# A change to a kernel

A Trainium2 kernel in raw Bass. Each change is traced through the code before it is run; then its result is given, and at the end why.

## The inputs

From the reference program:

~~~python
kernel_name = 'mk_seq_postln_d1_jaxref_r8_3904c6'
_drawn_inputs = setup_inputs
def setup_inputs(seed: int=0):
    np.random.seed(seed)
    _w = jnp.asarray
    def _L0_attn_setup():
        import jax, jax.numpy as jnp
        import numpy as np
        D_MODEL, N_HEADS, BATCH, SEQ = (128, 16, 2, 256)
        def get_freqs(seq, n_dim):
            inv_freq = 1.0 / 10000.0 ** (jnp.arange(0, n_dim, 2, dtype=jnp.float32) / n_dim)
            pos = jnp.arange(seq, dtype=jnp.float32)
            return pos[:, None] * inv_freq[None, :]
        def rope(x, freq):
            cos = jnp.cos(freq)[None, :, None, :]
            sin = jnp.sin(freq)[None, :, None, :]
            x1, x2 = (x[..., ::2], x[..., 1::2])
            r1 = x1 * cos - x2 * sin
            r2 = x1 * sin + x2 * cos
            return jnp.stack([r1, r2], axis=-1).reshape(x.shape)
        key = jax.random.key(seed)
        ks = jax.random.split(key, 5)
        w_scale = 0.01
        return {'x': jax.random.normal(ks[0], (BATCH, SEQ, D_MODEL), dtype=jnp.float32), 'qw': jax.random.normal(ks[1], (D_MODEL, D_MODEL), dtype=jnp.float32) * w_scale, 'kw': jax.random.normal(ks[2], (D_MODEL, D_MODEL), dtype=jnp.float32) * w_scale, 'vw': jax.random.normal(ks[3], (D_MODEL, D_MODEL), dtype=jnp.float32) * w_scale, 'ow': jax.random.normal(ks[4], (D_MODEL, D_MODEL), dtype=jnp.float32) * w_scale}
    _L0_attn_in = _L0_attn_setup()
    def _L0_ffn_setup():
        import jax, jax.numpy as jnp
        import numpy as np
        B, S, D, F, E, K = (4, 256, 128, 512, 4, 2)
        key = jax.random.key(seed)
        k = jax.random.split(key, 6)
        x = jax.random.normal(k[0], (B, S, D), jnp.float32)
        router_w = jax.random.normal(k[1], (D, E), jnp.float32) * D ** (-0.5)
        router_b = jnp.zeros((E,), jnp.float32)
        w1 = jax.random.normal(k[2], (E, D, F), jnp.float32) * 0.02
        w3 = jax.random.normal(k[3], (E, D, F), jnp.float32) * 0.02
        w2 = jax.random.normal(k[4], (E, F, D), jnp.float32) * 0.02
        return {'x': x, 'router_w': router_w, 'router_b': router_b, 'w1': w1, 'w3': w3, 'w2': w2}
    _L0_ffn_in = _L0_ffn_setup()
    _d = {'L0_attn_x': _L0_attn_in['x'], 'L0_attn_qw': _L0_attn_in['qw'], 'L0_attn_kw': _L0_attn_in['kw'], 'L0_attn_vw': _L0_attn_in['vw'], 'L0_attn_ow': _L0_attn_in['ow'], 'L0_ffn_router_w': _L0_ffn_in['router_w'], 'L0_ffn_router_b': _L0_ffn_in['router_b'], 'L0_ffn_w1': _L0_ffn_in['w1'], 'L0_ffn_w3': _L0_ffn_in['w3'], 'L0_ffn_w2': _L0_ffn_in['w2']}
    _x0 = _d['L0_attn_x']
    _d['L0_attn_x'] = jax.random.normal(jax.random.fold_in(jax.random.key(seed), 1), (2, 1024, 128), dtype=_x0.dtype)
    del _x0
    return _d
def setup_inputs(seed=0):
    import zlib
    import numpy as np
    out = dict(_drawn_inputs(seed))
    spreads = {'L0_ffn_router_b': (0.0, 0.8)}
    factors = {'L0_attn_qw': 8.0,
     'L0_attn_kw': 8.0,
     'L0_attn_vw': 8.0,
     'L0_attn_ow': 8.0,
     'L0_ffn_router_w': 8.0,
     'L0_ffn_w1': 6.408,
     'L0_ffn_w3': 6.392,
     'L0_ffn_w2': 6.372}
    for name, (base, spread) in spreads.items():
        noise = np.random.default_rng([zlib.crc32(name.encode()), seed]).standard_normal(out[name].shape)
        drawn = base * np.exp(spread * noise) if base else spread * noise
        out[name] = jnp.asarray(drawn.astype(out[name].dtype))
    for name, factor in factors.items():
        out[name] = (out[name] * factor).astype(out[name].dtype)
    return out
~~~

## The kernel

This version passes the check below. Parts that the changes do not touch are left out, as marked.

~~~python
from contextlib import ExitStack
import numpy as np
import concourse.bass as bass
from concourse import mybir
F32 = mybir.dt.float32
F32R = mybir.dt.float32r
BF16 = mybir.dt.bfloat16
ALU = mybir.AluOpType
ACT = mybir.ActivationFunctionType
AX = mybir.AxisListType
P = 128
B, S, D = 2, 1024, 128
H = 16
DH = D // H
E, F = 4, 512
T = B * S
EPS = 1e-5
GH = 4
QD = P // GH
NG = H // GH
GROUPS = B * NG
CH = 512
NC = S // CH
CHUNKS = T // CH
TI = CH // P
NB = CH // QD
KT = S // P
QROWS = 3 * DH + 2
KROWS = 3 * DH
MASKED = -1e30
FT = F // P
UNITS = E * FT
S_UNITS = [(0, j, 0) for j in range(CH // QD)]
S_UNITS += [(1, j, half) for j in range(CH // QD, S // QD) for half in range(2)]
T_UNITS = [(c, kt, h) for c in range(NC) for kt in range(TI * (c + 1)) for h in range(GH)]
NS = len(S_UNITS)
NT = len(T_UNITS)
SEG_S = [sum(u[0] == c for u in S_UNITS) for c in range(NC)]
SEG_T = [sum(u[0] == c for u in T_UNITS) for c in range(NC)]
NPV = NT // GH
SB = 3
TB = 3
HB = 4
PB = 3
C_STEPS = 14
C_FROM, C_EVERY = 6, 3
PROJ_FIRST = 6
PROJ_AT = (4, 9, 13)
S_LATE, S_EARLY = 0, 2
# ... lines 50 to 54 left out
    def s_work(units):
        return sum(60 + min(CH, QD * (j + 1) - half * CH) for _, j, half in units)
    def t_work(units):
        return sum(60 + CH - P * max(0, kt - TI * c) for (c, kt, _), _ in units)
# ... lines 59 to 100 left out
PROLOGUE = stage_plan(True, False)
STEADY = stage_plan(True, True)
LAST = stage_plan(False, True)
SMALL_0 = sum(x[0] in ("MROWS", "NORM") for x in PROLOGUE)
SMALL = sum(x[0] in ("MROWS", "NORM") for x in STEADY)
PIECE = 3 * E * F // (GROUPS - 2)
assert NS % SB == 0 and NT % TB == 0 and NPV % PB == 0
W2_LAG = 3
EO_STEP = FT + W2_LAG
TR_STEP = EO_STEP + 1
Y_STEP = TR_STEP + 1
VAR_STEP = Y_STEP + UNITS - FT
RSTD_STEP = VAR_STEP + 1
Z_STEP = VAR_STEP + 2
HEAD = Z_STEP + 1 - UNITS
assert HEAD + C_STEPS <= HEAD + UNITS and Y_STEP + UNITS > Z_STEP
def transformer_block(nc, x_tok, x_feat, qw, kw, vw, ow, router_w, router_b, w_all,
# ... lines 118 to 120 left out
    with ctx:
        def sb(name, shape, dt=F32):
            return ctx.enter_context(nc.sbuf_tensor(name, shape, dt))
        def sem(name):
            return ctx.enter_context(nc.semaphore(name))
        bank = [ctx.enter_context(nc.psum_tensor(f"bank{i}", [P, CH], F32)) for i in range(8)]
        s_bank, t_bank, o_bank, small_bank = bank[0:3], bank[3:6], bank[6], bank[7]
        q_dram = nc.dram_tensor("q_scratch", (B * H, QROWS, S), F32).ap()
        k_dram = nc.dram_tensor("k_scratch", (B * H, QD, S), F32).ap()
        cos_sb, sin_sb = sb("cos_sb", [P, S]), sb("sin_sb", [P, S])
        ident = sb("ident", [P, P])
        mask_f = sb("mask_f", [P, QD])
        ident_b, mask_b = sb("ident_b", [P, P], BF16), sb("mask_b", [P, QD], BF16)
        tri = sb("tri", [P, 2, E * E])
        wqk = sb("wqk", [P, 4, D])
        wv, wo = sb("wv", [P, D]), sb("wo", [P, D])
        rw, rb = sb("rw", [P, E]), sb("rb", [P, E])
        xT = sb("xT", [P, T])
        x_res = sb("x_res", [P, T // P, D])
        w_raw = sb("w_raw", [P, PIECE])
        w_hi, w_lo = sb("w_hi", [P, 3 * E * F], F32R), sb("w_lo", [P, 3 * E * F], F32R)
        by_cos, by_sin = sb("by_cos", [P, 2, CH]), sb("by_sin", [P, 2, CH])
        roped = sb("roped", [P, 2, CH])
        rope_hi, rope_lo = sb("rope_hi", [P, 2, CH]), sb("rope_lo", [P, 2, CH])
        q_op = [sb(f"q_op{u}", [P, S // QD, GH, QD], F32R) for u in range(2)]
        k_op = [sb(f"k_op{u}", [P, S], F32R) for u in range(2)]
        v_op = [sb(f"v_op{u}", [P, KT, GH, QD]) for u in range(2)]
        num = sb("num", [P, PB, GH, CH])
        maxima = sb("maxima", [P, 2, S // QD])
        neg_max = [sb(f"neg_max{c}", [P, 2 * CH // QD]) for c in range(NC)]
        max_rows = [sb(f"max_rows{c}", [2 * CH // QD, P]) for c in range(NC)]
        o_sb = [sb(f"o_sb{c}", [P, CH]) for c in range(NC)]
        rden = sb("rden", [P, TI, GH])
        merged = sb("merged", [P, GROUPS + 1, S // P, QD])
        v_tok = sb("v_tok", [P, T // P, D])
        mg_w, mg_t, x1_w, x1_tw = (sb(n, [P, CH]) for n in ("mg_w", "mg_t", "x1_w", "x1_tw"))
        resid = sb("resid", [P, CH])
        x1 = xT[:, :].rearrange("p (t d) -> p t d", d=D)
        flat = [q_op[u][:, :, :, :].rearrange("p j h q -> p (j h q)") for u in range(2)]
        x1_hi, x1_lo = flat[0][:, 0:T], flat[0][:, T:2 * T]
        stats, mv = sb("stats", [P, TI, 6]), sb("mv", [P, TI, 2])
        veps, rstd, minus_half = sb("veps", [P, TI]), sb("rstd", [P, TI]), sb("minus_half", [P, TI])
        logits = sb("logits", [P, TI, E])
        gt, ge = sb("gt", [P, TI, E, E]), sb("ge", [P, TI, E, E])
        rank, chosen = sb("rank", [P, TI, E]), sb("chosen", [P, TI, E])
        top, gate_w, second = sb("top", [P, TI]), sb("gate_w", [P, TI, E]), sb("second", [P, TI])
        gates = sb("gates", [P, T // P, E])
        hid_hi, hid_lo = (flat[1][:, i * HB * CH:(i + 1) * HB * CH].rearrange("p (n t) -> p n t", n=HB)
                          for i in range(2))
        hid, silu_sb, eo_sb = num[:, 0, :, :], num[:, 1, 0:2, :], num[:, 1, 2:4, :]
        y_sb, z_sb = (num[:, 2, i, :].rearrange("p (i d) -> p i d", i=TI) for i in range(2))
        ld_proj, ld_v, ld_tab, ld_res, ld_small = (sem(n) for n in (
            "ld_proj", "ld_v", "ld_tab", "ld_res", "ld_small"))
        ld_x = [sem(f"ld_x{ch}") for ch in range(CHUNKS)]
        ld_w = sem("ld_w")
        zeros_stored = sem("zeros_stored")
        ops_filled = sem("ops_filled")
        q_loaded = [[sem(f"q_loaded{u}{c}") for c in range(NC)] for u in range(2)]
        k_loaded = [[sem(f"k_loaded{u}{c}") for c in range(NC)] for u in range(2)]
        v_laid = [sem(f"v_laid{u}") for u in range(2)]
        rot_ready, proj_ready, turned, roped_ready, hi_ready, lo_ready = (sem(n) for n in (
            "rot_ready", "proj_ready", "turned", "roped_ready", "hi_ready", "lo_ready"))
        hilo_stored = [sem(f"hilo_stored{i}") for i in range(2)]
        v_proj, v_cleared, v_copied = (sem(n) for n in ("v_proj", "v_cleared", "v_copied"))
        s_ready, s_reduced = sem("s_ready"), sem("s_reduced")
        t_ready, t_exped = sem("t_ready"), sem("t_exped")
        masked, pv_done, o_copied = sem("masked"), sem("pv_done"), sem("o_copied")
        max_split, small_ready, small_read = sem("max_split"), sem("small_ready"), sem("small_read")
        rows_loaded = [sem(f"rows_loaded{c}") for c in range(NC)]
        dve_step, dve_turn, pool_turn = sem("dve_step"), sem("dve_turn"), sem("pool_turn")
        w_split, w_hi_done, small_cast = sem("w_split"), sem("w_hi_done"), sem("small_cast")
        c_mg, c_mgt, c_mgs, c_y, c_var, c_rstd, c_x1, c_x1t, c_hi, c_log, c_lo, c_tanh, c_store, c_top = (
            sem(n) for n in ("c_mg", "c_mgt", "c_mgs", "c_y", "c_var", "c_rstd", "c_x1", "c_x1t",
                             "c_hi", "c_log", "c_lo", "c_tanh", "c_store", "c_top"))
        c_done = sem("c_done")
        f_ab, f_silu, f_hid, f_hi, f_lo, f_eo, f_tr, f_y = (sem(n) for n in (
            "f_ab", "f_silu", "f_hid", "f_hi", "f_lo", "f_eo", "f_tr", "f_y"))
        f_w2 = sem("f_w2")
        c_step, f_step = sem("c_step"), sem("f_step")
        f_var, f_rstd, f_z = sem("f_var"), sem("f_rstd"), sem("f_z")
        out_stored = sem("out_stored")
        block = ctx.enter_context(nc.Block())
        @block.sync
        def _(sp):
            sp.sem_inc(out_stored, 16)
            for w, i in ((qw, 0), (kw, 2)):
                sp.dma_start(wqk[:, i, :], w).then_inc(ld_proj, 16)
            for ch in range(CHUNKS):
                sp.dma_start(xT[:, ch * CH:(ch + 1) * CH], x_feat[:, ch * CH:(ch + 1) * CH]).then_inc(ld_x[ch], 16)
                if ch == 0:
                    sp.dma_start(cos_sb[:, :], cos_t).then_inc(ld_tab, 16)
                    sp.dma_start(sin_sb[:, :], sin_t).then_inc(ld_tab, 16)
                    sp.dma_start(wv[:, :], vw).then_inc(ld_v, 16)
            for dst, src in ((ident[:, :], ident_d), (mask_f[:, :], mask_d)):
                sp.dma_start(dst, src).then_inc(ld_small, 16)
            sp.wait_ge(ops_filled, 1)
            sp.dma_start(q_dram[:, KROWS:QROWS, :],
                         flat[0][0:B * H * 2, 0:S].bitcast(F32))\
                .then_inc(zeros_stored, 16)
            sp.wait_ge(ops_filled, 2)
            for b in range(B):
                sp.dma_start(k_dram[b * H:(b + 1) * H, KROWS:QD, :], k_op[0][:, :].bitcast(F32))\
                    .then_inc(zeros_stored, 16)
            def load_q(n, u, c):
                for h in range(GH):
                    sp.dma_start(q_op[u][h * QD:h * QD + QROWS, c * NB:(c + 1) * NB, h, :].bitcast(F32),
                                 q_dram[bass.ds(n * GH + h, 1), :, c * CH:(c + 1) * CH]
                                 .rearrange("g r t -> (g r) t")).then_inc(q_loaded[u][c], 16)
            def load_k(n, u, c):
                sp.dma_start(k_op[u][:, c * CH:(c + 1) * CH].bitcast(F32),
                             k_dram[bass.ds(n * GH, GH), :, c * CH:(c + 1) * CH]
                             .rearrange("g r t -> (g r) t")).then_inc(k_loaded[u][c], 16)
            def store(n):
                ch, is_k = divmod(n, 2)
                b, c = divmod(ch, NC)
                cols = slice(c * CH, (c + 1) * CH)
                heads = slice(b * H, (b + 1) * H)
                dram = k_dram if is_k else q_dram
                hi_at, lo_at = ((0, 2), 1) if is_k else ((0, 1), 2)
                sp.wait_ge(hi_ready, n + 1)
                for r in hi_at:
                    sp.dma_start(dram[heads, r * DH:(r + 1) * DH, cols],
                                 rope_hi[:, n % 2, :])\
                        .then_inc(hilo_stored[n % 2], 16)
                sp.wait_ge(lo_ready, n + 1)
                sp.dma_start(dram[heads, lo_at * DH:(lo_at + 1) * DH, cols],
                             rope_lo[:, n % 2, :])\
                    .then_inc(hilo_stored[n % 2], 16)
            def stored(chunks):
                for i in range(2):
                    sp.wait_ge(hilo_stored[i], 3 * 16 * chunks)
            for n in range(2 * NC):
                store(n)
                if n == 2 * NC - 2:
                    sp.wait_ge(zeros_stored, 16 * (1 + B))
                    stored(1)
                    load_q(0, 0, 0)
                    load_k(0, 0, 0)
# ... lines 259 to 272 left out
            def stage(plan, s, u, small, load=False):
                n = s - 1
                v = 1 - u
                for step in plan:
# ... lines 277 to 290 left out
                    if step == ("T", 1, TI, 0, 0):
                        sp.wait_ge(t_ready, NT * n + SEG_T[0] + TI * GH)
                        load_k(s + 1, v, 0)
                        sp.wait_ge(w_split, 1 + n)
                        sp.dma_start(w_raw[:, :], w_all[:, bass.ds(n * PIECE, PIECE)]).then_inc(ld_w, 16)
                    if step == ("END",):
                        sp.wait_ge(t_ready, NT * n + NT)
# ... lines 298 to 305 left out
            with sp.Fori(0, CHUNKS) as ch:
                sp.wait_ge(f_z, 1 + ch + 1)
                sp.dma_start(out[bass.ds(ch * CH, CH), :].rearrange("(t p) d -> p t d", p=P), z_sb[:, :, :])\
                    .then_inc(out_stored, 16)
            sp.wait_ge(out_stored, 16 * CHUNKS + 16)
        @block.gpsimd
        def _(pool):
# ... lines 313 to 325 left out
            def lay_v(g, b, u):
                pool.tensor_copy(v_op[u][:, :, :, 0:DH],
                                 v_tok[:, bass.ds(b * KT, KT), bass.ds(g * GH * DH, GH * DH)]
                                 .rearrange("p k (h d) -> p k h d", h=GH)).then_inc(v_laid[u], 1)
            def stage(plan, n, u, split=False):
                for step in plan:
# ... lines 332 to 348 left out
                    if split and step == ("T", 0, 0, GH - 1, 1):
                        pool.wait_ge(w_hi_done, n + 1)
                        pool.tensor_tensor(w_lo[:, bass.ds(n * PIECE, PIECE)], w_raw[:, :],
                                           w_hi[:, bass.ds(n * PIECE, PIECE)].bitcast(F32), ALU.subtract)\
                            .then_inc(w_split, 1)
            pool.wait_ge(v_cleared, 4)
# ... lines 355 to 361 left out
            def between(ch, r, first=False):
                if r == 2:
                    pool.wait_ge(c_var, ch + 1)
                    pool.tensor_tensor(rstd[:, :], veps[:, :], minus_half[:, :], ALU.pow).then_inc(c_rstd, 1)
            def experts(ch, n):
                if 1 <= n <= UNITS:
                    m = n - 1
                    pool.wait_ge(f_hi, ch * UNITS + m + 1)
                    pool.wait_ge(f_w2, ch * UNITS + m + 1)
                    pool.tensor_tensor(hid_lo[:, m % HB, :], hid[:, m % HB, :], hid_hi[:, m % HB, :].bitcast(F32),
                                       ALU.subtract).then_inc(f_lo, 1)
                if n == RSTD_STEP:
                    pool.wait_ge(f_var, ch + 1)
                    pool.tensor_tensor(rstd[:, :], veps[:, :], minus_half[:, :], ALU.pow).then_inc(f_rstd, 1)
# ... lines 376 to 388 left out
        def _(act):
            for credit in (c_hi, c_mgs, c_store, o_copied):
                act.sem_inc(credit, 1)
            act.wait_ge(ld_proj, 32)
            for i in (0, 2):
                pair = wqk[:, i, :].rearrange("p (n two) -> p n two", two=2)
                turn = wqk[:, i + 1, :].rearrange("p (n two) -> p n two", two=2)
                act.activation(turn[:, :, 0], pair[:, :, 1], ACT.Copy, scale=-1.0)
                act.activation(turn[:, :, 1], pair[:, :, 0], ACT.Copy).then_inc(rot_ready, 1)
            for n in range(2 * CHUNKS):
                if n == 4:
                    act.wait_ge(ld_small, 16 * 2)
                    act.activation(ident_b[:, :], ident[:, :], ACT.Copy).then_inc(small_cast, 1)
                    act.activation(mask_b[:, :], mask_f[:, :], ACT.Copy).then_inc(small_cast, 1)
                if n % 2 == 1:
                    ch = n // 2
                    act.wait_ge(v_proj, ch + 1)
                    act.activation(v_tok[:, ch * TI:(ch + 1) * TI, :].rearrange("p k d -> p (k d)"),
                                   bank[3][:, :], ACT.Copy).then_inc(v_copied, 1)
                act.wait_ge(roped_ready, n + 1)
                if n >= 2:
                    act.wait_ge(hilo_stored[n % 2], 3 * 16 * (n // 2))
                act.activation(rope_hi[:, n % 2, :].bitcast(F32R), roped[:, n % 2, :], ACT.Copy)\
                    .then_inc(hi_ready, 1)
            act.sem_inc(t_exped, TB)
            def stage(plan, n, split=False):
                scale = float(DH) ** -0.5
                for step in plan:
                    if split and step == ("T", 0, 0, 0, 1):
                        act.wait_ge(ld_w, (n + 1) * 16)
                        act.activation(w_hi[:, bass.ds(n * PIECE, PIECE)], w_raw[:, :], ACT.Copy)\
                            .then_inc(w_hi_done, 1)
                    if step[0] == "T":
                        _, c, kt, h, ahead = step
                        k = NT * ahead + T_UNITS.index((c, kt, h))
                        off = P * max(0, kt - TI * c)
                        t = k // GH
                        act.wait_ge(t_ready, NT * n + k + 1)
                        if h == 0:
                            act.wait_ge(pv_done, NPV * n + t + 1)
                        act.activation(num[:, t % PB, h, off:CH], t_bank[k % TB][:, off:CH], ACT.Exp, scale=scale)\
                            .then_inc(t_exped, 1)
                    if step[0] == "OCOPY":
                        c = step[1]
                        act.wait_ge(pv_done, PB + NPV * n + (TI if c == 0 else NPV))
                        act.wait_ge(small_ready, SMALL_0 + SMALL * n + (2 if c == NC - 1 else 0))
                        act.activation(o_sb[c][:, :], o_bank[:, :], ACT.Copy).then_inc(o_copied, 1)
                    if step[0] == "C":
                        between(0, 0, 0, step[1], first=True)
            stage(PROLOGUE, -1)
            with act.Fori(0, GROUPS // 2 - 1) as i:
                stage(STEADY, i * 2, split=True)
                stage(STEADY, i * 2 + 1, split=True)
            stage(STEADY, GROUPS - 2)
            def between(ch, b, c, r, first=False):
                turns = bank[0] if first else bank[7]
                if r == 0:
                    act.wait_ge(small_read, SMALL_0 + (GROUPS - first) * SMALL)
                    act.wait_ge(c_mgt, 1 + ch)
                    act.activation(mg_w[:, :].rearrange("p (i g r) -> p i g r", i=TI, g=NG),
                                   merged[:, bass.ds(b * NG + 1, NG), bass.ds(c * TI, TI), :]
                                   .rearrange("p g i r -> p i g r"), ACT.Copy).then_inc(c_mg, 1)
                if r == 1:
                    act.wait_ge(c_mgt, 1 + ch + 1)
                    act.wait_ge(c_y, 1 + ch)
                    act.activation(mg_t[:, :], turns[:, :], ACT.Copy).then_inc(c_mgs, 1)
                if r == 6:
                    act.wait_ge(c_x1t, 1 + ch + 1)
                    act.wait_ge(c_log, 1 + ch)
                    act.wait_ge(c_lo, 1 + ch)
                    act.activation(x1_hi[:, bass.ds(ch * CH, CH)], turns[:, :], ACT.Copy)
                    act.activation(x1_tw[:, :], turns[:, :], ACT.Copy).then_inc(c_hi, 1)
                    act.wait_ge(c_x1, 1 + ch + 1)
                    act.activation(x1[:, bass.ds(ch * TI, TI), :].rearrange("p i d -> p (i d)"), x1_w[:, :], ACT.Copy)\
                        .then_inc(c_store, 1)
                if r == 11:
                    act.wait_ge(c_top, 1 + ch + 1)
                    act.wait_ge(c_done, ch * 2 + 1)
                    act.activation(gate_w[:, :, :], logits[:, :, :], ACT.Tanh).then_inc(c_tanh, 1)
            def experts_hi(ch, n):
                if 1 <= n <= UNITS:
                    m = n - 1
                    act.wait_ge(f_hid, ch * UNITS + m + 1 + 2)
                    act.wait_ge(f_w2, ch * UNITS + m + 1)
                    act.activation(hid_hi[:, m % HB, :], hid[:, m % HB, :], ACT.Copy).then_inc(f_hi, 1)
                if n >= EO_STEP and (n - EO_STEP) % FT == 0 and n < EO_STEP + UNITS:
                    e = (n - EO_STEP) // FT
                    act.wait_ge(f_w2, ch * UNITS + (FT * (e + 1) + HB))
                    act.wait_ge(f_tr, ch * E + e + 1)
                    act.activation(eo_sb[:, e % 2, :], bank[4 + e % 2][:, :], ACT.Copy).then_inc(f_eo, 1)
            def experts_silu(ch, n):
                if n < UNITS:
                    act.wait_ge(f_ab, ch * UNITS + n + 1)
                    act.wait_ge(f_hid, ch * UNITS + n + 1)
                    act.activation(silu_sb[:, n % 2, :], bank[2 * (n % 2)][:, :], ACT.Silu).then_inc(f_silu, 1)
            stage(LAST, GROUPS - 1)
            act.sem_inc(f_eo, 2)
            for n in range(HEAD):
                experts_hi(0, n)
                experts_silu(0, n)
            with act.Fori(0, CHUNKS - 1) as i:
                for n in range(HEAD, HEAD + UNITS):
                    experts_hi(i, n)
                    if n >= UNITS:
                        experts_hi(i + 1, n - UNITS)
                    between(i + 1, (i + 1) // NC, (i + 1) % NC, n - HEAD)
                    experts_silu(i, n)
                    if n >= UNITS:
                        experts_silu(i + 1, n - UNITS)
            for n in range(HEAD, Z_STEP + 1):
                experts_hi(CHUNKS - 1, n)
                experts_silu(CHUNKS - 1, n)
        @block.vector
        def _(dve):
            for credit in (c_lo, c_done, c_x1, c_top, f_y, f_z):
                dve.sem_inc(credit, 1)
            steps = [0]
            def step_done(ins, looped=None):
                steps[0] += 1
                ins.then_inc(dve_step, 1)
                dve.wait_ge(dve_step, steps[0])
            dve.sem_inc(s_reduced, SB)
            dve.sem_inc(f_hid, 2)
            dve.sem_inc(f_lo, HB)
            for u in range(2):
                dve.memset(v_op[u][:, :, :, :], 0.0).then_inc(v_cleared, 1)
            dve.wait_ge(v_cleared, 2)
            for u in range(2):
                dve.memset(v_op[u][:, :, :, DH:DH + 1], 1.0).then_inc(v_cleared, 1)
            dve.wait_ge(ld_tab, 32)
            def split_rope(n):
                dve.wait_ge(hi_ready, n + 1)
                if n >= 2:
                    dve.wait_ge(hilo_stored[n % 2], 3 * 16 * (n // 2))
                dve.tensor_tensor(rope_lo[:, n % 2, :].bitcast(F32R), roped[:, n % 2, :], rope_hi[:, n % 2, :],
                                  ALU.subtract).then_inc(lo_ready, 1)
# ... lines 525 to 552 left out
            def stage(plan, s, chain, small):
                done = 0
                for step in plan:
# ... lines 556 to 569 left out
                            chain = chain + 2
                    if step[0] == "P":
                        rotate(step[1])
                    if step[0] == "MROWS":
                        _, c, use = step
                        dve.wait_ge(small_ready, small + use + 1)
                        dve.tensor_copy(max_rows[c][:, :], small_bank[0:2 * CH // QD, 0:P]).then_inc(small_read, 1)
                    if step[0] == "NORM":
                        _, c, use = step
                        slot = s - 1 if c == NC - 1 and use < SMALL - 1 else s
                        view = small_bank[:, :].rearrange("p (i h r) -> p i h r", i=TI, h=GH)
                        dve.wait_ge(small_ready, small + use + 1)
                        dve.reciprocal(rden[:, :, :], view[:, :, :, DH]).then_inc(dve_step, 1)
                        dve.wait_ge(dve_step, chain + 1)
                        chain = chain + 1
                        dve.tensor_tensor(
                            merged[:, bass.ds(slot, 1), c * TI:(c + 1) * TI, :]
                            .rearrange("p g i (h d) -> p (g i) h d", h=GH),
                            view[:, :, :, 0:DH], rden[:, :, :].unsqueeze(3).broadcast_to([P, TI, GH, DH]),
                            ALU.mult).then_inc(small_read, 1)
                    if step[0] == "C":
                        between(0, step[1], first=True)
            CHAIN_0, CHAIN = 3, 3 + NC
            base = steps[0]
            stage(PROLOGUE, 0, base, 0)
            with dve.Fori(0, GROUPS // 2 - 1) as i:
                for u in range(2):
                    stage(STEADY, i * 2 + (1 + u), i * (2 * CHAIN) + (base + CHAIN_0 + u * CHAIN),
                          i * (2 * SMALL) + (SMALL_0 + u * SMALL))
            stage(STEADY, GROUPS - 1, base + CHAIN_0 + (GROUPS - 2) * CHAIN, SMALL_0 + (GROUPS - 2) * SMALL)
            last_base = base + CHAIN_0 + (GROUPS - 1) * CHAIN
            def variance(src, step_sem, chain, var_sem):
                for i in range(TI):
                    dve.bn_stats(stats[:, i, :], src(i)).then_inc(step_sem, 1)
                for i in range(TI):
                    dve.wait_ge(step_sem, chain + (i + 1))
                    dve.sem_inc(dve_turn, 1)
                    dve.bn_aggr(mv[:, i, :], stats[:, i, :]).then_inc(step_sem, 1)
                dve.wait_ge(step_sem, chain + 2 * TI)
                dve.tensor_scalar(veps[:, :], mv[:, :, 1], EPS, None, ALU.add).then_inc(var_sem, 1)
            def normalise(src, dst, done_sem):
                for i in range(TI):
                    ins = dve.tensor_scalar(dst(i), src(i), mv[:, i, 0:1], rstd[:, i:i + 1], ALU.subtract, ALU.mult)
                ins.then_inc(done_sem, 1)
            def between(ch, r, first=False):
                C_CHAIN = 1 + 2 * TI + 12
                turns = bank[0] if first else bank[7]
                def then(ins, k):
                    ins.then_inc(c_step, 1)
                    dve.wait_ge(c_step, ch * C_CHAIN + k)
                k = 1 + 2 * TI
                if r == 1:
                    dve.wait_ge(c_y, 1 + ch + 1)
                    then(dve.tensor_tensor(resid[:, :], turns[:, :],
                                           x_res[:, bass.ds(ch * TI, TI), :].rearrange("p i d -> p (i d)"), ALU.add), 1)
                    variance(lambda i: resid[:, i * D:(i + 1) * D], c_step, ch * C_CHAIN + 1, c_var)
                if r == 4:
                    dve.wait_ge(c_x1t, 1 + ch)
                    dve.wait_ge(c_store, 1 + ch)
                    dve.wait_ge(c_rstd, ch + 1)
                    normalise(lambda i: resid[:, i * D:(i + 1) * D], lambda i: x1_w[:, i * D:(i + 1) * D], c_x1)
                if r == 6:
                    dve.wait_ge(c_hi, 1 + ch + 1)
                    dve.tensor_tensor(x1_lo[:, bass.ds(ch * CH, CH)], x1_tw[:, :],
                                      x1_hi[:, bass.ds(ch * CH, CH)].bitcast(F32), ALU.subtract).then_inc(c_lo, 1)
                a = logits[:, :, :].unsqueeze(2).broadcast_to([P, TI, E, E])
                z = logits[:, :, :].unsqueeze(3).broadcast_to([P, TI, E, E])
                upper = tri[:, 0:1, :].broadcast_to([P, TI, E * E])
                lower = tri[:, 1:2, :].broadcast_to([P, TI, E * E])
                gt_f, ge_f = (m[:, :, :, :].rearrange("p i e j -> p i (e j)") for m in (gt, ge))
                if r == 9:
                    dve.wait_ge(c_log, 1 + ch + 1)
                    then(dve.tensor_tensor(logits[:, :, :], turns[:, 0:TI * E].rearrange("p (i e) -> p i e", i=TI),
                                           rb[:, :].unsqueeze(1).broadcast_to([P, TI, E]), ALU.add), k + 1)
                    then(dve.tensor_tensor(gt[:, :, :, :], a, z, ALU.is_gt), k + 2)
                    then(dve.tensor_tensor(ge[:, :, :, :], a, z, ALU.is_ge), k + 3)
                    then(dve.tensor_tensor(gt_f, gt_f, upper, ALU.mult), k + 4)
                if r == 10:
                    then(dve.tensor_tensor(ge_f, ge_f, lower, ALU.mult), k + 5)
                    then(dve.tensor_tensor(gt_f, gt_f, ge_f, ALU.add), k + 6)
                    then(dve.tensor_reduce(rank[:, :, :], gt[:, :, :, :], AX.X, ALU.add), k + 7)
                    then(dve.tensor_reduce(top[:, :], logits[:, :, :], AX.X, ALU.max), k + 8)
                    then(dve.tensor_scalar(chosen[:, :, :], rank[:, :, :], 1.5, None, ALU.is_lt), k + 9)
                    then(dve.tensor_tensor(logits[:, :, :], logits[:, :, :],
                                           top[:, :].unsqueeze(2).broadcast_to([P, TI, E]), ALU.subtract), k + 10)
                    then(dve.tensor_tensor(gate_w[:, :, :], logits[:, :, :], chosen[:, :, :], ALU.mult), k + 11)
                    then(dve.tensor_reduce(second[:, :], gate_w[:, :, :], AX.X, ALU.add), k + 12)
                    dve.scalar_tensor_tensor(logits[:, :, :], second[:, :].unsqueeze(2).broadcast_to([P, TI, E]), -0.5,
                                             logits[:, :, :], ALU.mult, ALU.add).then_inc(c_top, 1)
                if r == C_STEPS - 1:
                    dve.wait_ge(c_tanh, ch + 1)
                    dve.tensor_scalar(gate_w[:, :, :], gate_w[:, :, :], 0.5, 0.5, ALU.mult, ALU.add)\
                        .then_inc(c_done, 1)
                    dve.wait_ge(c_done, 1 + 2 * ch + 1)
                    dve.tensor_tensor(gates[:, bass.ds(ch * TI, TI), :], gate_w[:, :, :], chosen[:, :, :],
                                      ALU.mult).then_inc(c_done, 1)
                    dve.wait_ge(c_done, 1 + 2 * ch + 2)
            def experts(ch, n):
                if n < UNITS:
                    dve.wait_ge(f_silu, ch * UNITS + n + 1)
                    dve.wait_ge(f_lo, ch * UNITS + n + 1)
                    dve.tensor_tensor(hid[:, n % HB, :], bank[2 * (n % 2) + 1][:, :], silu_sb[:, n % 2, :],
                                      ALU.mult).then_inc(f_hid, 1)
                if n >= Y_STEP and (n - Y_STEP) % FT == 0 and n < Y_STEP + UNITS:
                    e = (n - Y_STEP) // FT
                    dve.wait_ge(f_tr, ch * E + e + 1 + 2)
                    dve.wait_ge(f_y, 1 + ch * E + e)
                    if e == 0:
                        dve.wait_ge(f_z, ch + 1)
                        dve.wait_ge(c_store, 1 + ch + 1)
                    for i in range(TI):
                        before = y_sb[:, i, :] if e else \
                            x1[:, bass.ds(ch * TI + i, 1), :].rearrange("p i d -> p (i d)")
                        ins = dve.scalar_tensor_tensor(
                            y_sb[:, i, :], bank[6][:, i * D:(i + 1) * D],
                            gates[:, bass.ds(ch * TI + i, 1), e:e + 1].rearrange("p i e -> p (i e)"),
                            before, ALU.mult, ALU.add)
                    ins.then_inc(f_y, 1)
                if n == VAR_STEP:
                    dve.wait_ge(f_y, 1 + ch * E + E)
                    variance(lambda i: y_sb[:, i, :], f_step, ch * (2 * TI), f_var)
                if n == Z_STEP:
                    dve.wait_ge(out_stored, ch * 16 + 16)
                    dve.wait_ge(f_rstd, ch + 1)
                    normalise(lambda i: y_sb[:, i, :], lambda i: z_sb[:, i, :], f_z)
            dve.wait_ge(ld_small, 16 * 6)
            dve.wait_ge(ld_res, 16)
# ... lines 697 to 708 left out
        def _(pe):
# ... lines 710 to 740 left out
                def once(semaphore, value, key):
                    if key not in seen:
                        seen.add(key)
                        pe.wait_ge(semaphore, value)
# ... lines 745 to 772 left out
                        pe.matmul(t_bank[k % TB][:, off:CH].rearrange("p (j q) -> p j q", q=QD),
                                  k_op[w][:, kt * P:(kt + 1) * P],
                                  q_op[w][:, c * NB + off // QD:(c + 1) * NB, h, :], start=True, stop=True)\
                            .then_inc(t_ready, 1)
                    if step[0] == "PV":
                        _, c, kt = step
                        t = kt + (TI if c > 0 else 0)
                        off = P * max(0, kt - TI * c)
                        once(v_laid[v], turn_v, "v")
                        if kt == 0:
                            pe.wait_ge(o_copied, 1 + NC * n + c)
                        pe.wait_ge(t_exped, TB + NT * n + GH * (t + 1))
                        if kt >= TI * c:
                            pe.wait_ge(masked, NC * TI * n + kt + 1)
                        for h in range(GH):
                            ins = pe.matmul(o_bank[h * QD:(h + 1) * QD, off:CH], v_op[v][:, kt, h, :],
                                            num[:, t % PB, h, off:CH], start=kt == 0, stop=kt == TI * (c + 1) - 1,
                                            tile_position=(0, h * QD))
                        ins.then_inc(pv_done, 1)
                    if step[0] == "MROWS":
                        _, c, use = step
                        g = s if (c == 0 or plan is PROLOGUE) else n
                        pe.wait_ge(max_split, NC * g + c + 1)
                        pe.wait_ge(small_read, small + use)
                        pe.transpose(small_bank[0:2 * CH // QD, 0:P], neg_max[c][:, :], ident[:, :])\
                            .then_inc(small_ready, 1)
                    if step[0] == "NORM":
                        _, c, use = step
                        mine = c == 0 or use == SMALL - 1
                        pe.wait_ge(o_copied, 1 + NC * n + ((c + 1) if mine else 0))
                        pe.wait_ge(small_read, small + use)
                        for i in range(TI):
                            ins = pe.transpose(small_bank[:, i * P:(i + 1) * P], o_sb[c][:, i * P:(i + 1) * P],
                                               ident[:, :])
                        ins.then_inc(small_ready, 1)
                    if step[0] == "C":
                        between(0, step[1], first=True)
            stage(PROLOGUE, 0, 0, 1, 0, 0)
            pe.wait_ge(ops_filled, 5)
            with pe.Fori(0, GROUPS // 2 - 1) as i:
                stage(STEADY, i * 2 + 1, 1, i + 1, i + 1, i * (2 * SMALL) + SMALL_0)
                stage(STEADY, i * 2 + 2, 0, i + 2, i + 1, i * (2 * SMALL) + (SMALL_0 + SMALL))
            stage(STEADY, GROUPS - 1, 1, GROUPS // 2, GROUPS // 2, SMALL_0 + (GROUPS - 2) * SMALL)
            def between(ch, r, first=False):
                turns = bank[0] if first else bank[7]
                if r == 0:
                    pe.wait_ge(c_mg, ch + 1)
                    pe.wait_ge(c_top, 1 + ch)
                    for i in range(TI):
                        ins = pe.transpose(turns[:, i * P:(i + 1) * P], mg_w[:, i * P:(i + 1) * P], ident[:, :])
                    ins.then_inc(c_mgt, 1)
                if r == 1:
                    pe.wait_ge(c_mgs, 1 + ch + 1)
                    for i in range(TI):
                        ins = pe.matmul(turns[:, i * D:(i + 1) * D], mg_t[:, i * P:(i + 1) * P], wo[:, :],
                                        start=True, stop=True)
                    ins.then_inc(c_y, 1)
                if r == 5:
                    pe.wait_ge(c_x1, 1 + ch + 1)
                    for i in range(TI):
                        ins = pe.transpose(turns[:, i * P:(i + 1) * P], x1_w[:, i * P:(i + 1) * P], ident[:, :])
                    ins.then_inc(c_x1t, 1)
                if r == 8:
                    pe.wait_ge(c_hi, 1 + ch + 1)
                    for i in range(TI):
                        ins = pe.matmul(turns[:, i * E:(i + 1) * E], x1_tw[:, i * P:(i + 1) * P], rw[:, :],
                                        start=True, stop=True)
                    ins.then_inc(c_log, 1)
            def experts(ch, n):
                if n < UNITS:
                    if n == 0:
                        pe.wait_ge(c_lo, 1 + ch + 1)
                    pe.wait_ge(f_hid, ch * UNITS + n + 1)
                    for w in range(2):
                        at = slice(w * E * F + n * P, w * E * F + (n + 1) * P)
                        for k, (ws, xs) in enumerate(((w_hi, x1_hi), (w_hi, x1_lo), (w_lo, x1_hi))):
                            ins = pe.matmul(bank[2 * (n % 2) + w][:, :], ws[:, at], xs[:, bass.ds(ch * CH, CH)],
                                            start=k == 0, stop=k == 2)
                    ins.then_inc(f_ab, 1)
                if W2_LAG <= n < UNITS + W2_LAG:
                    m = n - W2_LAG
                    e, f = divmod(m, FT)
                    if f == 0:
                        pe.wait_ge(f_eo, ch * E + e + 1)
                    pe.wait_ge(f_lo, ch * UNITS + m + 1 + HB)
                    at = slice(2 * E * F + m * P, 2 * E * F + (m + 1) * P)
                    for k, (ws, hs) in enumerate(((w_hi, hid_hi), (w_hi, hid_lo), (w_lo, hid_hi))):
                        ins = pe.matmul(bank[4 + e % 2][:, :], ws[:, at], hs[:, m % HB, :],
                                        start=f == 0 and k == 0, stop=f == FT - 1 and k == 2)
                    ins.then_inc(f_w2, 1)
                if n >= TR_STEP and (n - TR_STEP) % FT == 0 and n < TR_STEP + UNITS:
                    e = (n - TR_STEP) // FT
                    pe.wait_ge(f_eo, ch * E + e + 1 + 2)
                    pe.wait_ge(f_y, 1 + ch * E + e)
                    for i in range(TI):
                        ins = pe.transpose(bank[6][:, i * P:(i + 1) * P], eo_sb[:, e % 2, i * P:(i + 1) * P],
                                           ident[:, :])
                    ins.then_inc(f_tr, 1)
            pe.wait_ge(s_reduced, SB + NS * GROUPS)
            pe.wait_ge(w_split, 1 + GROUPS - 2)
            pe.wait_ge(ld_small, 16 * 6)
            stage(LAST, GROUPS, 0, 0, GROUPS // 2, SMALL_0 + (GROUPS - 1) * SMALL)
            pe.wait_ge(c_top, 2)
            pe.sem_inc(f_w2, HB)
            pe.sem_inc(f_tr, 2)
            for n in range(HEAD):
                experts(0, n)
            pe.wait_ge(small_read, SMALL_0 + GROUPS * SMALL)
            with pe.Fori(0, CHUNKS - 1) as i:
                for n in range(HEAD, HEAD + UNITS):
                    if n >= UNITS:
                        experts(i + 1, n - UNITS)
                    experts(i, n)
                    between(i + 1, n - HEAD)
            for n in range(HEAD, Z_STEP + 1):
                experts(CHUNKS - 1, n)
def kernel(**inputs):
    import concourse.bacc as bacc
    from concourse.bass_utils import run_bass_kernel_spmd
    x = np.ascontiguousarray(inputs["L0_attn_x"])
    tokens = x.reshape(T, D)
    w1 = inputs["L0_ffn_w1"].transpose(1, 0, 2).reshape(D, E * F)
    w3 = inputs["L0_ffn_w3"].transpose(1, 0, 2).reshape(D, E * F)
    w2 = inputs["L0_ffn_w2"].reshape(E * FT, P, D).transpose(1, 0, 2).reshape(P, E * F)
    inv_freq = np.float32(1.0) / np.float32(10000.0) ** (np.arange(0, DH, 2, dtype=np.float32) / np.float32(DH))
    freq = (np.arange(S, dtype=np.float32)[:, None] * inv_freq[None, :]).astype(np.float32)
    row = (np.arange(D) % DH) // 2
# ... lines 900 to 912 left out
    args = [nc.dram_tensor(f"in_{n}", a.shape, mybir.dt.from_np(a.dtype), kind="ExternalInput").ap()
            for n, a in arrays.items()]
    out = nc.dram_tensor("out_tokens", (T, D), F32, kind="ExternalOutput").ap()
# ... lines 916 to 919 left out
~~~

## The check

Each version is built for the chip and then run in the instruction-level simulator with its race detector on. The run must end, and the outputs must be finite and agree with the reference within bounds. A version can fail by a data race, a semaphore race, a deadlock, NaN or inf, wrong values, a read of memory that it has not written, or a refusal by the build. The simulator fills memory that was never written with NaN and refuses most reads of bytes that still belong to an earlier tile.

## Change 1, to the kernel above

~~~diff
--- before.py
+++ after.py
@@ -192,7 +192,7 @@
         c_mg, c_mgt, c_mgs, c_y, c_var, c_rstd, c_x1, c_x1t, c_hi, c_log, c_lo, c_tanh, c_store, c_top = (
             sem(n) for n in ("c_mg", "c_mgt", "c_mgs", "c_y", "c_var", "c_rstd", "c_x1", "c_x1t",
                              "c_hi", "c_log", "c_lo", "c_tanh", "c_store", "c_top"))
-        c_done = sem("c_done")
+        c_done, c_x1s = sem("c_done"), sem("c_x1s")
         f_ab, f_silu, f_hid, f_hi, f_lo, f_eo, f_tr, f_y = (sem(n) for n in (
             "f_ab", "f_silu", "f_hid", "f_hi", "f_lo", "f_eo", "f_tr", "f_y"))
         f_w2 = sem("f_w2")
@@ -454,10 +454,11 @@
                     act.activation(mg_t[:, :], turns[:, :], ACT.Copy).then_inc(c_mgs, 1)
                 if r == 6:
                     act.wait_ge(c_x1t, 1 + ch + 1)
+                    act.activation(x1_hi[:, bass.ds(ch * CH, CH)], turns[:, :], ACT.Copy).then_inc(c_hi, 1)
+                if r == 7:
                     act.wait_ge(c_log, 1 + ch)
-                    act.wait_ge(c_lo, 1 + ch)
-                    act.activation(x1_hi[:, bass.ds(ch * CH, CH)], turns[:, :], ACT.Copy)
-                    act.activation(x1_tw[:, :], turns[:, :], ACT.Copy).then_inc(c_hi, 1)
+                    act.activation(x1_tw[:, :], turns[:, :], ACT.Copy).then_inc(c_x1s, 1)
+                if r == 8:
                     act.wait_ge(c_x1, 1 + ch + 1)
                     act.activation(x1[:, bass.ds(ch * TI, TI), :].rearrange("p i d -> p (i d)"), x1_w[:, :], ACT.Copy)\
                         .then_inc(c_store, 1)
@@ -630,7 +631,7 @@
                     normalise(lambda i: resid[:, i * D:(i + 1) * D], lambda i: x1_w[:, i * D:(i + 1) * D], c_x1)
                 if r == 6:
                     dve.wait_ge(c_hi, 1 + ch + 1)
-                    dve.tensor_tensor(x1_lo[:, bass.ds(ch * CH, CH)], x1_tw[:, :],
+                    dve.tensor_tensor(x1_lo[:, bass.ds(ch * CH, CH)], turns[:, :],
                                       x1_hi[:, bass.ds(ch * CH, CH)].bitcast(F32), ALU.subtract).then_inc(c_lo, 1)
                 a = logits[:, :, :].unsqueeze(2).broadcast_to([P, TI, E, E])
                 z = logits[:, :, :].unsqueeze(3).broadcast_to([P, TI, E, E])
@@ -833,7 +834,8 @@
                         ins = pe.transpose(turns[:, i * P:(i + 1) * P], x1_w[:, i * P:(i + 1) * P], ident[:, :])
                     ins.then_inc(c_x1t, 1)
                 if r == 8:
-                    pe.wait_ge(c_hi, 1 + ch + 1)
+                    pe.wait_ge(c_x1s, ch + 1)
+                    pe.wait_ge(c_lo, 1 + ch + 1)
                     for i in range(TI):
                         ins = pe.matmul(turns[:, i * E:(i + 1) * E], x1_tw[:, i * P:(i + 1) * P], rw[:, :],
                                         start=True, stop=True)
~~~

### Trace

1. The diff, hunk by hunk.
 - Semaphores: adds `c_x1s`, with no credit in the printed lines.
 - ACT `r == 6`: drops the waits `c_log >= 1 + ch` and `c_lo >= 1 + ch`. `c_hi` now rises on the `x1_hi` copy from `turns`.
 - ACT `r == 7`: waits `c_log`, copies `turns` to `x1_tw`, raises `c_x1s`.
 - ACT `r == 8`: the `x1` store moves here from `r == 6`.
 - DVE `r == 6`: the first operand of the subtraction changes from `x1_tw` (SBUF) to `turns` (PSUM bank 0 when `first`, else bank 7).
 - PE `r == 8`: waits `c_x1s >= ch + 1` and `c_lo >= 1 + ch + 1` in place of `c_hi`.

2. Semaphore values. `c_x1s` starts at 0 and rises once per chunk, so PE waits for 1 at ch 0, 3 at ch 2 and 4 at ch 3, each being that chunk's own increment. `c_hi` has ACT's credit of 1 and rises once per chunk, so DVE's 2, 4 and 5 at ch 0, 2 and 3 mean the same. `c_lo` has DVE's credit of 1, and PE's 2 at ch 0 is DVE's first subtraction. Each of these has one incrementing engine after its credit, and every wait is a greater-or-equal one. No value can be met by another chunk's increment.

3. Removed waits. Did `c_lo >= 1 + ch` protect something still in use? It kept ACT from overwriting `x1_tw` while DVE's previous subtraction read it. DVE no longer reads `x1_tw`. `x1_hi` is written at `bass.ds(ch * CH, CH)`: columns 0 to 511 for ch 0, 1024 to 1535 for ch 2, 1536 to 2047 for ch 3. No chunk rewrites another's. The remaining reader of `x1_tw` is PE's `r == 8`, and `c_log >= 1 + ch` still stands before its rewrite at `r == 7`. PE's credit for `c_log` is not in the printed lines, but the wait value is unchanged.

4. Data into readers. `x1_lo` needs `turns` and `x1_hi`: `c_hi` follows ACT's copy, which followed `act.wait_ge(c_x1t, 1 + ch + 1)`. Logits need `x1_tw`: `c_x1s` is raised by that very copy. Experts need `x1_hi` and `x1_lo`: `pe.wait_ge(c_lo, 1 + ch + 1)` at n 0 follows DVE, which followed `c_hi`. PE overwrites columns 0 to 15 of `turns` at `r == 8` only after `c_x1s` (ACT's second read complete) and `c_lo` (DVE's read complete). No read-write order is missing on this bank.

5. Operands. The DVE subtraction has one PSUM input and one SBUF input, which satisfies the limit of one tensor input from PSUM. All start at partition 0, and the output stays SBUF F32R. The values equal those that `x1_tw` held, since that is a Copy from the same F32 bank into F32. Wrong values do not arise from this.

6. Progress. FT is 4 and UNITS 16, so EO_STEP = 7, Y_STEP = 9, VAR_STEP = 21, Z_STEP = 23 and HEAD = 8. In the loop n runs 8 to 23, and r = n − 8. r 6, 7 and 8 fall at n 14, 15 and 16. PE's `experts(i + 1, 0)` at n 16 needs `c_lo`, raised by DVE's r 6, which needs ACT's r 6 at n 14. PE's r 8 at n 16 needs ACT's r 7 at n 15. ACT's r 7 needs only the previous chunk's `c_log`. ACT's r 8 needs `c_x1`, raised at DVE r 4. DVE's first `c_store >= 1 + ch + 1` comes at that chunk's n 9, in the next trip for a loop chunk and after LAST for ch 0. None of these waits points forward in a cycle.

7. The moved `x1` store. It writes `x1`, on `xT`, from `x1_w`. DVE rewrites `x1_w` at the next chunk's r 4 only after `c_store >= 1 + ch`, which this copy raises. PE's transpose also reads `x1_w`, and `c_x1t` covers that. The later place does not expose `x1_w`.

8. Now the two readers of `turns`. Can ACT's r 7 copy and DVE's r 6 subtraction be in flight together? Both read the full 512 columns, all 128 partitions, of one bank. DVE starts on `c_hi`, raised when ACT's first copy ends. ACT's second copy waits only on `c_log >= 1 + ch`, a value from the previous chunk. Neither waits on the other: DVE's `c_lo` is waited on only by PE, and `c_x1s` only by PE. Before the change both ACT copies ended before `c_hi`, and DVE read SBUF, so this pair did not exist. The Trainium skill's PSUM page states that any two of TensorE, ScalarE and VectorE on one bank and quadrant collide, ScalarE read against VectorE read included, with bad data for the readers.

9. Is there an indirect order? In the loop, ACT's `experts_hi` at n 15 takes m = 14 and waits `f_hid >= ch * UNITS + 17`, which is DVE's hid for unit 14. If DVE's n 14 runs `between` ahead of `experts`, that wait would follow the subtraction on the strict FIFO. That part of the DVE loop is left out, so trips for ch 1 to 3 remain undecided.

10. For ch 0, `turns` is bank 0 and the steps come from `("C", r)` in LAST. Between ACT's r 6 and r 7 the printed ACT body can hold only T and OCOPY steps. These wait on `t_ready`, `pv_done` and `small_ready`, all PE semaphores. Could PE pass on DVE's r 6 progress? The printed PE waits in LAST are `t_exped`, `masked`, `o_copied`, `small_read` and `max_split`, besides the C waits. Only `small_read` comes from DVE in the printed lines, through MROWS and NORM. `stage_plan` is left out, so whether a NORM falls there is not visible. PE's `c_lo` wait comes at r 8, too late for r 7. No printed line orders the pair for ch 0: the bank conflict of step 8 is open.

11. Weighing. Values, slots, semaphores, operands and progress close. What stays open is the same-bank pair: `act.activation(x1_tw[:, :], turns[:, :], ACT.Copy)` against `dve.tensor_tensor(x1_lo..., turns[:, :], ...)`, unordered at least at ch 0 by the printed lines. Both accesses are reads, so a detector that looks only at read against write would let it go. Intervening exponentials may also keep them apart in time. The chip counts the pair as a collision, so the forecast is a PSUM bank conflict between ACT and DVE, met first in chunk 0. A pass is the alternative.

Verdict before the run: it fails with a data race (chance of passing: 36 in 100).

### Result

The version failed with a data race.

~~~text
PsumBankConflict: PSUM bank conflict (core 0): Activation READ(bank0) and the earlier DVE READ(bank0) both use PSUM bank 0, partitions 0-31, and nothing orders them: the earlier instruction is DVE instruction #513 and engine Activation is only synchronized with DVE instructions through #512.
Prior Instruction I-4786 : DVE TensorTensor wait:S[c_hi]>=2 out=[dt.float32r@q_op0_set+2048:[[4096, 128], [1, 512]]] in=[dt.float32@bank0_set:[[512, 128], [1, 512]], dt.float32@q_op0_set:[[4096, 128], [1, 512]]] op=AluOpType.subtract  update:S[c_lo]++1
Current Instruction I-2592 : ACT Activation wait:S[c_log]>=1 out=[dt.float32@x1_tw_set:[[512, 128], [1, 512]]] in=[dt.float32@bank0_set:[[512, 128], [1, 512]], 0, 1, 0] func=ActivationFunctionType.Copy  update:S[c_x1s]++1
Prior Instruction Traceback:
  File 
~~~

## Trying a fix

Step 8 found this pair and step 10 left it open for ch 0: DVE #513 subtracts from bank 0 after `c_hi >= 2`, while ACT's copy into `x1_tw` waits only for `c_log >= 1`, the credit's value. ACT therefore knows DVE only through #512.

~~~diff
--- before.py
+++ after.py
@@ -458,4 +458,5 @@
                 if r == 7:
                     act.wait_ge(c_log, 1 + ch)
+                    act.wait_ge(c_lo, 1 + ch + 1)
                     act.activation(x1_tw[:, :], turns[:, :], ACT.Copy).then_inc(c_x1s, 1)
                 if r == 8:
~~~

`c_lo >= 1 + ch + 1` counts DVE's credit and this chunk's subtraction, so ACT's second read starts after DVE's read ends, in every chunk and on both banks. The subtraction still needs only the first copy. The new risk is a deadlock: DVE's r 6 would have to need ACT's r 7, and its `c_hi` comes from r 6. The left-out plan and loop order leave a small doubt; a pass is likely. Chance of passing: 91 in 100.

The patched version passed the check.

The pass confirms that the added wait leaves no conflict or deadlock; the patched version was not run on a chip. It cures the fault and gives up the overlap of ACT's second read with the subtraction. PE's `c_lo` wait at `r == 8` is now implied by `c_x1s`. The words "the credit's value" before the run rest on a left-out line: the printed PE lines give `c_log` no credit. Waiting on `c_x1s` before DVE's subtraction would be another place, not run. In the loop it would deadlock if DVE's n 14 runs `between` ahead of `experts`: ACT reaches r 7 only after `experts_hi` at n 15, which waits for DVE's hid of unit 14. That order is in the left-out lines.

## Why change 1 failed

The deciding rule is on the Trainium skill's PSUM page: two engines on one bank and 32-partition quadrant collide, reads against reads included. Before the change both ACT copies ended before `c_hi` rose, and DVE read `x1_tw` in SBUF. A chip would be harmed if the two reads overlap: the page reports `PSUM_COLLISION` and wrong data for colliding readers. The failing version was not run on a chip here.

The trace in hindsight. The forecast was right. Step 8 decided it, finding the pair and the missing order, and step 10 carried it to chunk 0. The result settles step 11's doubt whether a detector would let two reads go: it does not. Step 6's counts recompute: HEAD is 23 + 1 − 16 = 8. Step 10's list of the printed PE waits is incomplete: it omits `once(v_laid[v], turn_v, "v")` at PV. The printed increment of `v_laid` is Pool's, so the step's conclusion stands. Step 6's "in the next trip for a loop chunk" does not hold for ch 3, whose n 9 comes after the loop; nothing there turns on it. Step 9 rested on the left-out DVE loop: whether chunks 1 to 3 were ordered in the failing version stays undecided. The patched version orders them by a wait of its own, whatever those lines say.

To carry over. When a change moves an operand from an SBUF copy to the PSUM bank itself, check that every other engine's access to that bank and quadrant, reads included, is ordered with it, by a wait of its own or by a chain of waits and program order.
